# A change to a kernel

A Trainium2 kernel in raw Bass. Each change is traced through the code before it is run; then its result is given, and at the end why.

## The inputs

The reference program's inputs, by name, type and shape:

~~~text
x: float32 [4, 1024, 256]
ctx_1024: float32 [4, 64, 256]
g_xattn: float32 [1]
g_ffn: float32 [1]
L0_xattn_Wq: float32 [256, 256]
L0_xattn_Wk: float32 [256, 256]
L0_xattn_Wv: float32 [256, 256]
L0_xattn_gru_wih: float32 [768, 256]
L0_xattn_gru_whh: float32 [768, 256]
L0_xattn_gru_bih: float32 [768]
L0_xattn_gru_bhh: float32 [768]
L0_xattn_slot_norm_w: float32 [256]
L0_xattn_input_norm_w: float32 [256]
L0_ffn_gate_w: float32 [16, 256]
L0_ffn_up_w: float32 [16, 1024, 256]
L0_ffn_up_b: float32 [16, 1024]
L0_ffn_gw: float32 [16, 1024, 256]
L0_ffn_gb: float32 [16, 1024]
L0_ffn_down_w: float32 [16, 256, 1024]
L0_ffn_down_b: float32 [16, 256]
L0_ffn_sh_gate_w: float32 [512, 256]
L0_ffn_sh_up_w: float32 [512, 256]
L0_ffn_sh_down_w: float32 [256, 512]
~~~

## The kernel

This version passes the check below. Parts that the changes do not touch are left out, as marked.

~~~python
import concourse.bass as bass
from concourse import mybir
from contextlib import ExitStack
F32 = mybir.dt.float32
F32R = mybir.dt.float32r
F16 = mybir.dt.float16
I32 = mybir.dt.int32
U32 = mybir.dt.uint32
ALU = mybir.AluOpType
ACT = mybir.ActivationFunctionType
AX = mybir.AxisListType.X
P = 128
GROUP = 512
BLK = GROUP // P
RSQRT_MAGIC = 0x5F3759DF
class Steps:
    def __init__(self, eng, sem, done=0):
        self.eng, self.sem, self.n = eng, sem, done
# ... lines 19 to 33 left out
def flamingo_kernel(nc, x, ctx_tok, tanh_in, wq, wk_t, wv_t, wih_t, whh_t, vectors, gate_t,
                    w_expert, gate_b, up_b, down_b, w_shared, out):
    T, D = x.shape
    M = ctx_tok.shape[0]
    B = 4
    MB = M // B
    KC = D // P
    G = T // GROUP
    PAIRS = B // 2
    GPP = G // PAIRS
    ITERS = 3
# ... lines 45 to 47 left out
    NB = GPP * BLK
    LOW = 32
    NR = LOW + NB
# ... lines 51 to 70 left out
    with ExitStack() as whole:
        def ps(name, shape, dt=F32):
            return whole.enter_context(nc.psum_tensor(name, shape, dt))
        def sem(name):
            return whole.enter_context(nc.semaphore(name))
        START = 16512
        class Region:
            def __init__(self, start, end):
                self.at, self.end = START + start, START + end
            def __call__(self, name, shape, dt=F32):
                size = 2 if dt == F16 else 4
                for n in shape[1:]:
                    size *= n
                tile = nc.alloc_sbuf_tensor_at(name, shape, dt, offset=self.at)
                self.at += -(-size // 32) * 32
                assert self.at <= self.end, (name, self.at - self.end)
                return tile
        fixed = Region(0, 544 + 98304)
        ident = fixed("ident", [P, P])
        tanh_g = fixed("tanh_g", [P, 2])
        slots = fixed("slots", [P, KC, T])
        slots_hi = fixed("slots_hi", [P, KC, T], F32R)
        slots_lo = fixed("slots_lo", [P, KC, T], F32R)
        O = 544
        END = O + 212288
        att = Region(O + 98304, O + 154624)
# ... lines 97 to 105 left out
        const = Region(O + 212096, END)
# ... lines 107 to 112 left out
        loop = Region(O + 154624, O + 212096)
# ... lines 114 to 141 left out
        before_end = Region(O + 98304, O + 105472)
        same_e = before_end("same_e", [P, P])
        before = before_end("before", [P, P])
# ... lines 145 to 148 left out
        sh_place = Region(O + 123904, O + 148480)
        sh_lo = sh_place("sh_lo", [P, FS, WCOL], F32R)
        sh_full = Region(O + 123904, O + 148480)("sh_full", [P, FS, WCOL])
        sh_hi = sh_place("sh_hi", [P, FS, WCOL], F32R)
        work = Region(O + 181248, O + 197632)("work", [P, 8, GROUP])
        small_place = Region(O + 208896, O + 212096)
# ... lines 155 to 175 left out
        after_gru = Region(O + 105472, O + 123904)
        hid_hi = after_gru("hid_hi", [P, FS, GROUP], F32R)
        hid_lo = after_gru("hid_lo", [P, FS, GROUP], F32R)
        b_gate = after_gru("b_gate", [P, E, FE])
        b_up = after_gru("b_up", [P, E, FE])
        ids_sb = after_gru("ids_sb", [P, E // BLK, BW], U32)
        after_state = Region(O + 148480, O + 181248)
        raw = after_state("raw", [P, FE, WCOL])
        silu = after_state("silu", [P, 2, GROUP])
        hid = after_state("hid", [P, 2, GROUP])
        after_attn = Region(O + 197632, O + 208896)
        got = after_attn("got", [P, BLK, ROW])
# ... lines 188 to 197 stand in the diff
        tok_h = lists("tok_h", [P, NW, E], F16)
        HALF_S = T * 4
        w_lo = tuple(Region(O + 32768 + i, O + 32768 + i + HALF_S)(f"w_lo{j}", [P, HALF_F, WCOL], F32R)
                     for j, i in enumerate((HALF_S, 0)))
        w_hi = tuple(Region(O + 65536 + i, O + 65536 + i + HALF_S)(f"w_hi{j}", [P, HALF_F, WCOL], F32R)
                     for j, i in enumerate((HALF_S, 0)))
        rows_place = Region(O, O + 8192)
        xt_hi = rows_place("xt_hi", [P, KC, GROUP], F32R)
        xt_lo = rows_place("xt_lo", [P, KC, GROUP], F32R)
        b_down = Region(O + 181248, O + 197632)("b_down", [P, E, D])
        side = ps("side", [P, 2, 512])
# ... lines 209 to 239 left out
        def turn_group(tile, banks):
            for blk in range(BLK):
                for k in range(KC):
                    last = nc.tensor.transpose(banks[:, k, blk * P:(blk + 1) * P], tile[:, blk, k * P:(k + 1) * P],
                                               ident[:, :])
            last.then_inc(t_x, 1)
        def first_low(dve, g):
            sl = slice(g * GROUP, (g + 1) * GROUP)
            dve.wait_ge(s_hi, g + 1)
            nc.vector.tensor_tensor(slots_lo[:, :, sl], slots[:, :, sl], slots_hi[:, :, sl].bitcast(F32),
                                    ALU.subtract).then_inc(s_lo, 1)
        with ExitStack() as setup:
            first = Region(O + 154624, O + 212096)
# ... lines 253 to 314 left out
            def _(act):
# ... lines 316 to 324 left out
                nc.scalar.activation(whh_hi[:, :, :], whh_sb[:, :, :], ACT.Copy).then_inc(a_whi, 1)
                for i, dst in enumerate((kp_t, vp_t)):
                    act.wait_ge(m_w, i + 1)
                    nc.scalar.activation(dst[:, :, :], banks[1 + i], ACT.Copy).then_inc(e_w, 1)
# ... lines 329 to 332 left out
                for k in range(KC):
                    last = nc.scalar.activation(kq_f[:, k, :], banks[0][:, k * M:(k + 1) * M], ACT.Copy,
# ... lines 335 to 338 left out
                for b in range(B):
                    lo = (b % 2) * MB
                    nc.scalar.activation(kq_hi[:, :, b, lo:lo + MB], kq_f[:, :, b * MB:(b + 1) * MB],
                                         ACT.Copy).then_inc(a_whi, 1)
                act.wait_ge(c_pool, C_PICK)
                for r in (0, LOW):
                    nc.scalar.activation(pick_group[r:r + NB, :, :], pick_f[:, :, :], ACT.Copy)
                for n in range(2 * PAIRS):
                    act.wait_ge(m_w, 4 + n)
                    nc.scalar.activation(vw_f[:, n // 2, (n % 2) * W:(n % 2 + 1) * W], banks[vw_bank[n]][:, 0:W],
                                         ACT.Copy).then_inc(e_w, 1)
                act.wait_ge(e_w, 3 + 2 * PAIRS)
                for b in range(2):
                    nc.scalar.activation(vw_hi[rows_of(b), :, b, :], vw_f[rows_of(b), :, :], ACT.Copy).then_inc(a_whi, 1)
                for g in range(G1):
                    act.wait_ge(s_s0, g + 1)
                    sl = slice(g * GROUP, (g + 1) * GROUP)
                    nc.scalar.activation(slots_hi[:, :, sl], slots[:, :, sl], ACT.Copy).then_inc(s_hi, 1)
# ... lines 357 to 360 left out
            def _(pool):
                nc.gpsimd.memset(ident[:, :], 0.0).then_inc(c_pool, 1)
# ... lines 363 to 367 left out
                nc.gpsimd.affine_select(out=ident[:, :], in_=ident[:, :], compare_op=ALU.not_equal, fill=1.0,
                                        base=0, pattern=[[-1, P]], channel_multiplier=1).then_inc(c_pool, 1)
# ... lines 370 to 379 left out
                for j in (*range(GPP), *range(LOW // BLK, LOW // BLK + GPP)):
                    nc.gpsimd.affine_select(out=own_block[:, :, :], in_=own_block[:, :, :], compare_op=ALU.not_equal,
                                            fill=1.0, base=-BLK * j, pattern=[[-1, BLK], [0, P]],
                                            channel_multiplier=1).then_inc(c_pool, 1)
                    n += 1
                    pool.wait_ge(c_pool, n)
                for h in range(2):
                    part = pick_f[:, h, :].rearrange("p (b m) -> p b m", b=2)
                    for sign, base in ((1, -BLK * h), (-1, BLK * h + BLK - 1)):
                        nc.gpsimd.affine_select(out=part, in_=part, compare_op=ALU.is_ge, fill=0.0, base=base,
                                                pattern=[[-sign * 2 * BLK, 2], [0, MB]],
                                                channel_multiplier=sign).then_inc(c_pool, 1)
# ... lines 392 to 396 left out
                nc.gpsimd.tensor_tensor(whh_lo[:, :, :], whh_sb[:, :, :], whh_hi[:, :, :].bitcast(F32),
                                        ALU.subtract).then_inc(p_wlo, 1)
                for b in range(B):
                    lo = (b % 2) * MB
                    pool.wait_ge(a_whi, 2 + b)
                    nc.gpsimd.tensor_tensor(kq_lo[:, :, b, lo:lo + MB], kq_f[:, :, b * MB:(b + 1) * MB],
                                            kq_hi[:, :, b, lo:lo + MB].bitcast(F32), ALU.subtract).then_inc(p_wlo, 1)
# ... lines 404 to 407 left out
            def _(pe):
                pe.wait_ge(c_pool, 11)
                pe.wait_ge(v0, V_PN)
                for t in range(M // P):
                    for k in range(KC):
                        last = nc.tensor.transpose(banks[0][:, k * M + t * P:k * M + (t + 1) * P],
                                                   ctx_sb[:, t, k * P:(k + 1) * P], ident[:, :])
# ... lines 415 to 446 left out
            def _(dve):
# ... lines 448 to 469 left out
                def normalise(g):
                    for t in range(g * BLK, (g + 1) * BLK):
                        nc.vector.tensor_scalar(xs[:, t, :], xs[:, t, :], mv[:, t, 0:1], rstd[:, t:t + 1],
                                                ALU.subtract, ALU.mult).then_inc(n_x, 1)
# ... lines 474 to 488 left out
                for b in range(2):
                    dve.wait_ge(a_whi, 1 + B + b + 1)
                    dve.wait_ge(z_vw, 1)
                    nc.vector.tensor_tensor(vw_lo[rows_of(b), :, b, :], vw_f[rows_of(b), :, :],
                                            vw_hi[rows_of(b), :, b, :].bitcast(F32), ALU.subtract).then_inc(v_wlo, 1)
# ... lines 494 to 497 left out
        with ExitStack() as main:
# ... lines 499 to 536 left out
            LAST = ITERS - 1
            RUN_UNITS = ITERS * UNITS
            TURN = LAST * UNITS + 2 * GPP
# ... lines 540 to 545 left out
            hg = work[:, 0:4, :].rearrange("p a t -> p (a t)").rearrange("p (s b d) -> p s b d", b=BLK, d=D)
# ... lines 547 to 564 left out
            HOT_K = HOT_A // KC
            hot_a0 = digits(work[:, :, :].rearrange("p a b -> p (a b)"), AW)
            hot_a1 = slots[:, :, 0:HOT_K].bitcast(F16).rearrange("p k (w n e) -> p k w n e", n=AW, e=BLK)
            hot_b0 = digits(flat_raw[:, 0:HOT_B], BW)
            hot_b1 = (digits(flat_raw[:, HOT_B:HOT_B + HOT_B // 2], BW), digits(flat_got[:, 0:HOT_B // 2], BW))
            assert HOT_B * 3 // 2 <= HALF_F * WCOL and HOT_B // 2 <= BLK * ROW and HOT_K <= G_BIS * GROUP
            l_sh, l_gw = sem("l_sh"), sem("l_gw")
            l_xg = [sem(f"l_xg{i}") for i in range(2)]
            w_rows = [sem(f"w_rows{i}") for i in range(2)]
            p2 = sem("p2")
            t_tok, t_h = sem("t_tok"), sem("t_h")
# ... lines 576 to 583 stand in the diff
            v_cnt, m_cnt, v_bis = sem("v_cnt"), sem("m_cnt"), sem("v_bis")
            v_tot, m_tot, v_slot, t_slot = sem("v_tot"), sem("m_tot"), sem("v_slot"), sem("t_slot")
            v_one, v_hot, m_ids, v_ids, w_ids = (sem(n) for n in ("v_one", "v_hot", "m_ids", "v_ids", "w_ids"))
            v_lo = sem("v_lo")
            l_b, l_bd = sem("l_b"), sem("l_bd")
            p_out, p_step, p_sums = sem("p_out"), sem("p_step"), sem("p_sums")
            g_add = sem("scattered")
            t_xt, a_xt, v_xt, v_wt = sem("t_xt"), sem("a_xt"), sem("v_xt"), sem("v_wt")
            a_w, v_w = sem("a_w"), sem("v_w")
            k_g, k_u, k_silu, k_hid, k_hi, k_lo, k_dn = (sem(f"k_{n}") for n in ("g", "u", "silu", "hid", "hi", "lo", "dn"))
            k_out, k_yo = sem("k_out"), sem("k_yo")
            def group_of(g):
                return slice(g * GROUP, (g + 1) * GROUP)
            def x_of(g):
                return x_ring[:, g % 2, :, :]
            def x_loaded(g):
                return l_xg[g % 2], 16 * (g // 2 + 1)
            def turned(banks):
                return banks.rearrange("p k (b q) -> p b k q", q=P)
            def slot_banks(g):
# ... lines 604 to 612 stand in the diff
                return wide[:, f % 2 * 2, :]
            def up_bank(f):
                return wide[:, f % 2 * 2 + 1, :]
            OWN_LO = G_BIS * FS + LAG
            def plus_x1(engine, g):
                yv = y[:, :, :].rearrange("p b (k q) -> p k b q", k=KC)
                x1 = slots[:, :, bass.ds(g * GROUP, GROUP)].rearrange("p k (b q) -> p k b q", q=P)
                engine.tensor_tensor(yv, yv, x1, ALU.add).then_inc(p_y, 1)
            def count_mm():
                return nc.tensor.matmul(small[:, 0:1], same_e[:, :], cnt[:, :], start=True, stop=True)
            def half_slice(h):
# ... lines 624 to 626 left out
            def _(sp):
# ... lines 628 to 645 left out
                def store_h(g):
# ... lines 647 to 650 left out
                    sp.dma_start(hrows[g], hg[:, g % 2, :, :]).then_inc(w_rows[g % 2], 16)
# ... lines 652 to 705 left out
            def _(pool):
# ... lines 707 to 719 left out
                with pool.Fori(0, ITERS - 1) as it:
                    for g in range(G):
# ... lines 722 to 729 left out
                        nc.gpsimd.tensor_tensor(slots_lo[:, :, sl], slots[:, :, sl], slots_hi[:, :, sl].bitcast(F32),
                                                ALU.subtract).then_inc(s_lo, 1)
                def iota_select(dst, src, op, fill, base):
                    nc.gpsimd.affine_select(out=dst[:, :], in_=src[:, :], compare_op=op, fill=fill, base=base,
                                            pattern=[[1, P]], channel_multiplier=-1).then_inc(p2, 1)
                def shared_lo(f):
                    pool.wait_ge(a_sh, f + 1)
                    nc.gpsimd.tensor_tensor(sh_lo[:, f, :], sh_full[:, f, :], sh_hi[:, f, :].bitcast(F32),
                                            ALU.subtract).then_inc(p_sh, 1)
                pool.wait_ge(m_x, TURN)
                pool.wait_ge(v_alo, 2 * PAIRS * ITERS)
# ... lines 741 to 756 stand in the diff
                pool.wait_ge(p2, 2)
                nc.gpsimd.tensor_copy(gw_hi[:, :, P - E:P], gw_f[:, :, :]).then_inc(p_gw, 1)
                pool.wait_ge(p_gw, 1)
                nc.gpsimd.tensor_tensor(gw_lo[:, :, P - E:P], gw_f[:, :, :], gw_hi[:, :, P - E:P].bitcast(F32),
                                        ALU.subtract).then_inc(p_gw, 1)
                for n in range(1 - G, G):
                    pool.wait_ge(p2, 3 + n + G - 1)
                    iota_select(same_e, same_e, ALU.not_equal, 1.0, -E * n)
                pool.wait_ge(p2, 3 + 2 * G - 1)
                iota_select(before, same_e, ALU.is_ge, 0.0, -1)
                nc.gpsimd.iota(part_i[:, :], pattern=[[0, 1]], base=0, channel_multiplier=1).then_inc(p2, 1)
                nc.gpsimd.iota(four_i[:, :, :], pattern=[[0, BW], [1, BLK]], base=0, channel_multiplier=0).then_inc(p2, 1)
                nc.gpsimd.iota(tok_i[:, :], pattern=[[P, BLK], [GROUP, G]], base=-HALF_T,
                               channel_multiplier=1).then_inc(p2, 1)
                pool.wait_ge(p2, 3 + 2 * G + 3)
                nc.gpsimd.tensor_copy(tok_f[:, :], tok_i[:, :]).then_inc(p2, 1)
                def hidden_lo(n, f):
                    pool.wait_ge(a_hid, n + 3)
                    nc.gpsimd.tensor_tensor(hid_lo[:, f % FS, :], hid[:, f % 2, :], hid_hi[:, f % FS, :].bitcast(F32),
                                            ALU.subtract).then_inc(p_lo, 1)
# ... lines 777 to 829 left out
            def _(pe):
                def gru_unit(it, pair, g4, c, between=None):
# ... lines 832 to 838 left out
                    def from_slots(out, f, stop):
                        n = 0
                        for k in range(KC):
                            for w, s in ((whh_hi, slots_hi), (whh_hi, slots_lo), (whh_lo, slots_hi)):
# ... lines 843 to 877 left out
                def scores(s, pair, split_before, first=False):
                    if not first:
                        pe.wait_ge(v_attn, 2 * s)
                    for h in range(2):
# ... lines 882 to 884 left out
                        for b in range(2):
                            sl = tokens(pair, 2 * b + h)
                            for k in range(KC):
                                for w, x_ in ((kq_hi, slots_hi), (kq_hi, slots_lo), (kq_lo, slots_hi)):
# ... lines 889 to 892 left out
                def turn_rms(s):
                    pe.wait_ge(v_rmsd, s + 1)
                    nc.tensor.transpose(rms_b[:, 0:P], rms_parts[:, :], ident[:, :]).then_inc(m_rmst, 1)
# ... lines 896 to 908 left out
                def turn_rec(s):
                    pe.wait_ge(v_recd, s + 1)
                    nc.tensor.transpose(rms_b[:, 0:P], rec_parts[:, :], ident[:, :]).then_inc(m_rect, 1)
# ... lines 912 to 916 left out
                def half_iteration(it, pair, softmax, more):
                    s = 2 * it + pair + 1
                    first_run = G * it + GPP * pair + G
                    gru_unit(it, pair, 0, 0)
                    gru_unit(it, pair, 0, 1)
# ... lines 922 to 925 left out
                    gru_unit(it, pair, 1, 0, (lambda: spread_rms(s, 0)) if softmax else None)
                    if softmax:
                        spread_rms(s, 1)
                    gru_unit(it, pair, 1, 1)
                    if more:
                        sum_squares(pe, first_run, pair, 0, (v_ms, s + 1))
                    gru_unit(it, pair, 2, 0, (lambda: column_sums(s)) if softmax else None)
                    if softmax:
                        turn_rec(s)
                    gru_unit(it, pair, 2, 1, (lambda: spread_rec(s)) if softmax else None)
                    if more:
                        sum_squares(pe, first_run + 1, pair, 1, (v_ms, s + 1))
                    gru_unit(it, pair, 3, 0)
                    gru_unit(it, pair, 3, 1)
# ... lines 940 to 964 left out
                def turn_slots(g, *free):
                    pe.wait_ge(v_new, LAST * G + g + 2)
                    for wait in free:
                        pe.wait_ge(*wait)
                    for b in range(BLK):
                        for k in range(KC):
                            c0 = g * GROUP + b * P
                            last = nc.tensor.transpose(slot_banks(g)[:, k, b * P:(b + 1) * P], slots[:, k, c0:c0 + P],
                                                       ident[:, :])
                    last.then_inc(t_tok, 1)
                def turn_h(g, *free):
                    if g < G - 1:
                        pe.wait_ge(a_norm, g + 1)
                    else:
                        pe.wait_ge(v_norm, 1)
                    for wait in free:
# ... lines 981 to 989 stand in the diff
                    sl = group_of(g)
                    c0 = P - E - g * E
                    n = 0
                    for k in range(KC):
                        for w, h in ((gw_hi, slots_hi), (gw_hi, slots_lo), (gw_lo, slots_hi)):
                            n += 1
                            last = nc.tensor.matmul(logit[:, :], w[:, k, c0:c0 + P], h[:, k, sl],
                                                    start=(g == 0 and n == 1), stop=(g == G - 1 and n == 3 * KC))
                    return last
                def into_hidden(n, g, f, between=None):
                    sl = bass.ds(g * GROUP, GROUP)
                    for bank, s_m, s_v, c in ((gate_bank(f), m_g, a_silu, 0), (up_bank(f), m_u, v_hid, 2)):
                        pe.wait_ge(s_v, n + 1)
                        m = 0
                        for k in range(KC):
# ... lines 1005 to 1007 left out
                            for w, h in ((sh_hi, slots_hi), (sh_hi, slots_lo), (sh_lo, slots_hi)):
# ... lines 1009 to 1012 left out
                def out_of_hidden(n, g, f, low=None):
                    pe.wait_ge(*((p_lo, n + 3) if low is None else (v_lo, low - OWN_LO + 1)))
                    if f == 0:
                        pe.wait_ge(a_y, g + 1)
                    for b in range(BLK):
                        tok = slice(b * P, (b + 1) * P)
                        for m, (h, w) in enumerate(((hid_hi, sh_hi), (hid_lo, sh_hi), (hid_hi, sh_lo))):
                            last = nc.tensor.matmul(down[:, b // 2, (b % 2) * D:(b % 2 + 1) * D], h[:, f, tok],
                                                    w[:, f, 4 * P:6 * P], start=(f == 0 and m == 0 and b % 2 == 0),
                                                    stop=(f == FS - 1 and m == 2), skip_group_check=True)
                    last.then_inc(m_dn, 1)
                def body(g, f, between=None, low=None):
                    n = g * FS + f
                    into_hidden(n + LAG, g + (f + LAG) // FS, (f + LAG) % FS, between)
                    out_of_hidden(n, g, f, low)
                def late_body(g, f):
                    n = g * FS + f
                    body(g, f, low=n if n >= OWN_LO else None)
                def count_product(u):
                    pe.wait_ge(v_cnt, u + 1)
# ... lines 1033 to 1044 stand in the diff
                gru_unit(LAST, 1, 0, 1)
                turn_slots(2, (v_x1, 1))
                turn_slots(3, (v_x1, 2))
                gru_unit(LAST, 1, 1, 0)
                gru_unit(LAST, 1, 1, 1)
# ... lines 1050 to 1078 stand in the diff
                router(6)
                router(7).then_inc(m_log, 1)
                pe.wait_ge(p2, 3 + 2 * G)
                pe.wait_ge(p_sh, FS)
                into_hidden(0, 0, 0)
                into_hidden(1, 0, 1)
                pe.wait_ge(a_sg, 1)
                for c in range(BLK):
                    last = nc.tensor.transpose(logit[:, c * P:(c + 1) * P], sg[:, c * P:(c + 1) * P], ident[:, :])
                last.then_inc(t_score, 1)
                with pe.Fori(0, G_BIS) as g:
# ... lines 1090 to 1103 left out
                for c in range(BLK):
                    last = nc.tensor.transpose(logit[:, c * P:(c + 1) * P], slot[:, c * P:(c + 1) * P], ident[:, :])
                last.then_inc(t_slot, 1)
                late_body(G_BIS, 3)
                def token_ids(i):
                    pe.wait_ge(v_hot, i + 1)
                    for q in range(E // BLK):
                        for w in range(HW):
# ... lines 1112 to 1117 left out
                            last = nc.tensor.matmul(small[:, q * BW * BLK:(q + 1) * BW * BLK],
# ... lines 1119 to 1121 left out
                                                    stop=(i == HALVES - 1 and w == HW - 1), skip_group_check=True)
# ... lines 1123 to 1134 left out
                def turn_rows(e):
                    pe.wait_ge(g_in_, 16 * BLK * (e + 1))
                    for k in range(KC):
                        for j in range(BLK):
                            last = nc.tensor.transpose(exps[:, k, j * P:(j + 1) * P], got[:, j, k * P:(k + 1) * P],
                                                       ident[:, :])
# ... lines 1141 to 1154 left out
                def out_of_expert(e, f):
# ... lines 1156 to 1160 left out
                    for j in range(BLK):
                        tok = slice(j * P, (j + 1) * P)
                        for m, (h, w) in enumerate(((hid_hi, w_hi), (hid_lo, w_hi), (hid_hi, w_lo))):
                            last = nc.tensor.matmul(edown[:, j // 2, (j % 2) * D:(j % 2 + 1) * D], h[:, f % RING, tok],
                                                    w[f // HALF_F][:, f % HALF_F, 4 * P:6 * P], start=(f == 0 and m == 0 and j % 2 == 0),
                                                    stop=(f == FE - 1 and m == 2), skip_group_check=True)
# ... lines 1167 to 1196 left out
                def out_of_last(e, m):
# ... lines 1198 to 1202 left out
                    for j in range(2):
                        tok = slice(j * P, (j + 1) * P)
                        for i, (x_, w) in enumerate(((hid_hi, w_hi), (hid_lo, w_hi), (hid_hi, w_lo))):
                            last = nc.tensor.matmul(edown[:, h, j * D:(j + 1) * D], x_[:, f % RING, tok],
                                                    w[f // HALF_F][:, f % HALF_F, 4 * P:6 * P],
                                                    start=(f == 0 and i == 0 and j == 0),
                                                    stop=(f == FE - 1 and i == 2), skip_group_check=True)
# ... lines 1210 to 1222 left out
            def _(act):
                def gru_unit(it, pair, g4, c, scales=None, meanwhile=(), after=()):
                    u = it * UNITS + (pair * GPP + g4) * 2 + c
                    act.wait_ge(v_q, u + 2)
                    act.wait_ge(m_r, u + 1)
                    nc.scalar.activation(tr[:, c, :], gate_r[:, :], ACT.Tanh, bias=half_b_rz[:, c:c + 1],
                                         scale=0.5).then_inc(a_r, 1)
                    act.wait_ge(m_z, u + 1)
                    nc.scalar.activation(tz[:, g4 % 2, c, :], gate_z[:, :], ACT.Tanh, bias=half_b_rz[:, 2 + c:3 + c],
                                         scale=0.5).then_inc(a_z, 1)
                    if scales is not None:
                        scales()
                    act.wait_ge(m_h, u + 1)
                    nc.scalar.activation(hb[:, c, :], gate_h[:, :], ACT.Identity, bias=half_b_hn[:, c:c + 1],
                                         scale=0.5).then_inc(a_h, 1)
                    for step in meanwhile:
                        step()
                    act.wait_ge(v_pre, u + 2)
                    nc.scalar.activation(nn[:, c, :], pre[:, :], ACT.Tanh, bias=b_xn[:, c:c + 1]).then_inc(a_n, 1)
                    for step in after:
                        step()
                def slots_high(it, pair, g4):
                    act.wait_ge(v_new, it * G + pair * GPP + g4 + 2)
                    sl = tokens(pair, g4)
                    nc.scalar.activation(slots_hi[:, :, sl], slots[:, :, sl], ACT.Copy).then_inc(s_hi, 1)
                def copy_rms(s, h, first=False):
# ... lines 1249 to 1251 left out
                    nc.scalar.activation(rms_c[:, h, :], rms_b[:, :], ACT.Copy).then_inc(a_rms, 1)
# ... lines 1253 to 1256 left out
                def attention_hi(s, h):
                    act.wait_ge(v_attn, 2 * s + h + 1)
                    nc.scalar.activation(rms_c[:, h, :].bitcast(F32R), expo[:, h * GROUP:(h + 1) * GROUP],
                                         ACT.Copy).then_inc(a_attn, 1)
                def half_iteration(it, pair, softmax, more=True):
                    s = 2 * it + pair + 1
                    def high(g4):
                        return (lambda: slots_high(it, pair, g4),) if more else ()
# ... lines 1265 to 1270 left out
                    gru_unit(it, pair, 0, 0, None, (last_high,) if softmax else ())
                    gru_unit(it, pair, 0, 1)
                    if softmax:
                        gru_unit(it, pair, 1, 0, lambda: copy_rms(s, 0), high(0), (lambda: copy_rms(s, 1),))
                        gru_unit(it, pair, 1, 1, None, (lambda: exponentials(s),))
                    else:
                        gru_unit(it, pair, 1, 0, None, high(0))
                        gru_unit(it, pair, 1, 1)
                    gru_unit(it, pair, 2, 0, None, high(1))
                    gru_unit(it, pair, 2, 1, None, tuple((lambda h=h: attention_hi(s, h)) for h in range(2)) if softmax else ())
                    gru_unit(it, pair, 3, 0, None, high(2))
                    gru_unit(it, pair, 3, 1)
# ... lines 1283 to 1291 left out
                def first_slots(g):
                    sl = slice(g * GROUP, (g + 1) * GROUP)
                    act.wait_ge(t_x, g + 1)
                    nc.scalar.activation(slots[:, :, sl], turn_banks1(g), ACT.Copy).then_inc(s_s0, 1)
# ... lines 1296 to 1312 left out
                def shared_hi(f):
                    act.wait_ge(l_sh, 16)
                    nc.scalar.activation(sh_hi[:, f, :], sh_full[:, f, :], ACT.Copy).then_inc(a_sh, 1)
                def normalise_x1(g):
                    act.wait_ge(v_ln, CHAIN_OF[g] + 1)
                    if g >= 2:
                        act.wait_ge(w_rows[g % 2], 16 * (g // 2))
                        act.wait_ge(t_h, g - 1)
                    else:
                        act.wait_ge(d_attn[g], DMA_ATTN * PAIRS * ITERS)
                    for b in range(BLK):
                        t = g * BLK + b
                        last = nc.scalar.activation(hg[:, g % 2, b, :].rearrange("p (k q) -> p k q", k=KC),
                                                    slots[:, :, t * P:(t + 1) * P], ACT.Identity,
                                                    bias=shift2[:, t:t + 1], scale=rstd2[:, t:t + 1])
                    last.then_inc(a_norm, 1)
# ... lines 1329 to 1337 stand in the diff
                    nc.scalar.activation(silu[:, f % 2, :], gate_bank(f), ACT.Silu).then_inc(a_silu, 1)
                    act.wait_ge(v_hid, n + 3)
                    act.wait_ge(m_dn, n + 1)
                    nc.scalar.activation(hid_hi[:, f % FS, :], hid[:, f % 2, :], ACT.Copy).then_inc(a_hid, 1)
                def scale_sums(g):
                    act.wait_ge(m_dn, (g + 2) * FS)
                    act.wait_ge(w_y, 16 * g + 1)
                    nc.scalar.activation(y[:, :, :].rearrange("p b d -> p (b d)"),
                                         down[:, :, :].rearrange("p a c -> p (a c)"), ACT.Copy,
                                         scale=tanh_g[:, 1:2]).then_inc(a_y, 1)
                act.sem_inc(a_silu, 2)
                act.sem_inc(a_hid, 2)
                act.sem_inc(a_y, 1)
                act.sem_inc(w_y, 1)
                act.sem_inc(k_silu, 2)
                act.sem_inc(k_hi, 2)
                def steps(*todo):
                    return tuple((lambda step=step, g=g: step(g)) for step, g in todo)
                gru_unit(LAST, 1, 0, 0)
                gru_unit(LAST, 1, 0, 1, None, steps((shared_hi, 0), (shared_hi, 1)))
# ... lines 1358 to 1372 stand in the diff
                high(7)
                act.wait_ge(m_log, 1)
                nc.scalar.activation(sg[:, :], logit[:, :], ACT.Sigmoid).then_inc(a_sg, 1)
                nc.scalar.preload_act_table(ACT.Silu)
                hidden(0, 0)
                act.wait_ge(t_score, 1)
                nc.scalar.activation(score_t[:, :], logit[:, :], ACT.Copy).then_inc(a_score, 1)
                hidden(1, 1)
                def split(e, f):
                    if f % HALF_F == 0:
                        act.wait_ge(l_w[f // HALF_F], 16 * (e + 1))
                    act.wait_ge(k_dn, e * FE + f + 1)
                    nc.scalar.activation(w_hi[f // HALF_F][:, f % HALF_F, :], raw[:, f, :], ACT.Copy).then_inc(a_w, 1)
# ... lines 1386 to 1404 left out
                def rows_hi(e):
                    act.wait_ge(t_xt, e + 1)
                    nc.scalar.activation(xt_hi[:, :, :], exps[:, :, :], ACT.Copy).then_inc(a_xt, 1)
                def expert(e, more):
                    for f in range(FE):
# ... lines 1410 to 1421 left out
                        nc.scalar.activation(hid_hi[:, f % RING, :], hid[:, f % 2, :], ACT.Copy).then_inc(k_hi, 1)
# ... lines 1423 to 1431 left out
                for m in range(2 * FE):
# ... lines 1433 to 1441 left out
                    nc.scalar.activation(hid_hi[:, f % RING, 0:2 * P], hid[:, f % 2, 0:2 * P], ACT.Copy).then_inc(k_hi, 1)
            @block.vector
            def _(dve):
                def gru_group(it, pair, g4, first=(), second=()):
                    g = it * G + pair * GPP + g4
                    sl = tokens(pair, g4)
                    for c, between in enumerate((first, second)):
                        u = it * UNITS + (pair * GPP + g4) * 2 + c
                        dve.wait_ge(a_r, u + 2)
                        dve.wait_ge(a_h, u + 2)
                        nc.vector.scalar_tensor_tensor(pre[:, :], tr[:, c, :], 1.0, hb[:, c, :], ALU.add,
                                                       ALU.mult).then_inc(v_q, 1)
                        dve.wait_ge(v_q, u + 3)
                        dve.wait_ge(m_x, u + 1)
                        nc.vector.tensor_tensor(pre[:, :], pre[:, :], gate_x[:, :], ALU.add).then_inc(v_pre, 1)
                        for step in between:
                            step()
                    dve.wait_ge(a_n, u + 1)
                    nc.vector.tensor_tensor(dif[:, :, :], slots[:, :, sl], nn[:, :, :], ALU.subtract).then_inc(v_mix, 1)
                    dve.wait_ge(v_mix, 2 * g + 1)
                    dve.wait_ge(a_z, u + 2)
                    nc.vector.scalar_tensor_tensor(dif[:, :, :], tz[:, g4 % 2, :, :], 1.0, dif[:, :, :], ALU.add,
                                                   ALU.mult).then_inc(v_mix, 1)
                    dve.wait_ge(v_mix, 2 * g + 2)
                    nc.vector.scalar_tensor_tensor(slots[:, :, sl], dif[:, :, :], 0.5, nn[:, :, :], ALU.mult,
                                                   ALU.add).then_inc(v_new, 1)
# ... lines 1468 to 1481 left out
                def two_parts(parts, full, v_high, count, v_done):
                    high, low = parts[:, 0:NB].bitcast(F32R), parts[:, LOW:NR].bitcast(F32R)
                    nc.vector.tensor_copy(high, full[:, :]).then_inc(v_high, 1)
                    dve.wait_ge(v_high, count)
                    nc.vector.tensor_tensor(low, full[:, :], parts[:, 0:NB], ALU.subtract).then_inc(v_done, 1)
# ... lines 1487 to 1527 left out
                def attention_lo(s, h):
                    dve.wait_ge(a_attn, 2 * s + h + 1)
                    nc.vector.tensor_tensor(expo[:, half_of(h)].bitcast(F32R), expo[:, half_of(h)], rms_c[:, h, :],
                                            ALU.subtract).then_inc(v_alo, 1)
                def half_iteration(it, pair, softmax):
                    s = 2 * it + pair + 1
                    if not softmax:
                        for g4 in range(GPP):
                            gru_group(it, pair, g4)
                        return
                    gru_group(it, pair, 0, (), (lambda: token_rms(s, 1 - pair), lambda: spread_steps(s)))
                    gru_group(it, pair, 1, (lambda: scale_scores(s, 0), lambda: scale_scores(s, 1), lambda: maximum(s)),
                              (lambda: token_sum(s),))
                    csum_reciprocal(s)
                    gru_group(it, pair, 2, (lambda: spread_reciprocal(s), lambda: attention_half(s, 0),
                                            lambda: attention_half(s, 1)))
                    gru_group(it, pair, 3, (lambda: attention_lo(s, 0), lambda: attention_lo(s, 1)))
# ... lines 1545 to 1570 left out
                for g in range(G1, G):
                    sl = slice(g * GROUP, (g + 1) * GROUP)
                    dve.wait_ge(s_s0, g + 1)
                    if g < G - 1:
                        nc.vector.tensor_copy(slots_hi[:, :, sl], slots[:, :, sl]).then_inc(s_hi, 1)
# ... lines 1576 to 1581 left out
                def add_x(g):
                    dve.wait_ge(t_tok, g + 1)
                    dve.wait_ge(*x_loaded(g))
                    for k in range(KC):
                        last = nc.vector.scalar_tensor_tensor(
                            slots[:, k, group_of(g)].rearrange("p (b q) -> p b q", q=P),
# ... lines 1588 to 1594 left out
                def chain(q):
                    first, last = CHAINS[q][0] * BLK, (CHAINS[q][-1] + 1) * BLK
                    own = slice(first, last)
                    dve.wait_ge(v_st, last)
                    for t in range(first, last):
                        st.add(nc.vector.bn_aggr(mv2[:, t, :], stats2[:, t, :]))
                    st.wait()
                    st.do(nc.vector.tensor_scalar(var2[:, own], mv2[:, own, 1], LN_EPS, None, ALU.add))
                    rsqrt_steps(nc.vector, st.do, rstd2[:, own], var2[:, own], rtmp2[:, own])
                    nc.vector.scalar_tensor_tensor(shift2[:, own], mv2[:, own, 0], -1.0, rstd2[:, own], ALU.mult,
                                                   ALU.mult).then_inc(v_ln, 1)
                def first_x1(*groups):
                    for g in groups:
                        add_x(g)
                        statistics(g)
                dve.sem_inc(v_hid, 2)
                dve.sem_inc(k_out, 1)
# ... lines 1612 to 1620 stand in the diff
                dve.wait_ge(w_rows[g % 2], 16 * (g // 2))
                dve.wait_ge(t_h, g - 1)
                for t in range(g * BLK, (g + 1) * BLK):
                    last = nc.vector.tensor_scalar(
# ... lines 1625 to 1634 stand in the diff
                st.add(nc.vector.memset(ones[:, :], 1.0))
                st.do(nc.vector.memset(cand[:, :], 1 << 29))
                dve.wait_ge(p2, 3 + 2 * G + 4)
                st.add(nc.vector.tensor_copy(own_e[:, :, :], four_i[:, :, :]))
                st.do(nc.vector.tensor_scalar(part_i[:, :], part_i[:, :], BLK - 1, None, ALU.bitwise_and))
                st.do(nc.vector.tensor_copy(part_f[:, :], part_i[:, :]))
                st.add(nc.vector.tensor_scalar(own_e[:, :, :], own_e[:, :, :], part_f[:, :], None, ALU.is_equal))
                dve.wait_ge(p_bit, 1)
                dve.wait_ge(a_sg, 1)
                def bisect_count(u):
                    nc.vector.tensor_scalar(slot[:, :], sg[:, :], cand[:, 0:1].bitcast(F32), 0.0, ALU.is_ge, ALU.add,
# ... lines 1646 to 1672 left out
                def own_low(n):
                    dve.wait_ge(a_hid, n + 3)
                    nc.vector.tensor_tensor(hid_lo[:, n % FS, :], hid[:, n % 2, :], hid_hi[:, n % FS, :].bitcast(F32),
                                            ALU.subtract).then_inc(v_lo, 1)
# ... lines 1677 to 1760 left out
                def split(e, f):
                    dve.wait_ge(a_w, e * FE + f + 1)
                    nc.vector.tensor_tensor(w_lo[f // HALF_F][:, f % HALF_F, :], raw[:, f, :],
                                            w_hi[f // HALF_F][:, f % HALF_F, :].bitcast(F32), ALU.subtract).then_inc(v_w, 1)
# ... lines 1765 to 1773 left out
                def rows_lo(e):
                    dve.wait_ge(a_xt, e + 1)
                    nc.vector.tensor_tensor(xt_lo[:, :, :], exps[:, :, :], xt_hi[:, :, :].bitcast(F32),
                                            ALU.subtract).then_inc(v_xt, 1)
# ... lines 1778 to 1799 left out
                def expert(e, more):
                    for f in range(FE):
# ... lines 1802 to 1813 left out
                        nc.vector.tensor_tensor(hid_lo[:, f % RING, :], hid[:, f % 2, :],
                                                hid_hi[:, f % RING, :].bitcast(F32), ALU.subtract).then_inc(k_lo, 1)
# ... lines 1816 to 1838 left out
                for m in range(2 * FE):
# ... lines 1840 to 1848 left out
                    nc.vector.tensor_tensor(hid_lo[:, f % RING, 0:2 * P], hid[:, f % 2, 0:2 * P],
                                            hid_hi[:, f % RING, 0:2 * P].bitcast(F32), ALU.subtract).then_inc(k_lo, 1)
# ... lines 1851 to 1903 left out
~~~

## The check

Each version is built for the chip and then run in the instruction-level simulator with its race detector on. The run must end, and the outputs must be finite and agree with the reference within bounds. A version can fail by a data race, a semaphore race, a deadlock, NaN or inf, wrong values, a read of memory that it has not written, or a refusal by the build. The simulator fills memory that was never written with NaN and refuses most reads of bytes that still belong to an earlier tile.

## Change 1, to the kernel above

~~~diff
--- before.py
+++ after.py
@@ -188,10 +188,8 @@
         y = after_attn("y", [P, BLK, D])
         score_t = after_attn("score_t", [P, GROUP])
         parts_end = Region(O + 208128, O + 208896)
-        neg_i = parts_end("neg_i", [P, P], F32R)
         bit_i = parts_end("bit_i", [P, 32], I32)
         bit_f = parts_end("bit_f", [P, 32])
-        neg_f = Region(O + 103296, O + 105472)("neg_f", [P, P])
         lists = Region(O + 32768, O + 32768 + GPP * GROUP * 4)
         hi_f = lists("hi_f", [P, GROUP], F16)
         lo_f = lists("lo_f", [P, GROUP], F16)
@@ -576,8 +574,8 @@
             v2 = sem("v2")
             v_x1, v_st, v_ln, a_norm, v_norm = (
                 sem(n) for n in ("v_x1", "v_st", "v_ln", "a_norm", "v_norm"))
-            a_hh, m_sub, a_hlo, v_hlo = sem("a_hh"), sem("m_sub"), sem("a_hlo"), sem("v_hlo")
-            p_gw, p_sh, a_sh, p_neg, p_bit = (sem(n) for n in ("p_gw", "p_sh", "a_sh", "p_neg", "p_bit"))
+            a_hh, v_hlo = sem("a_hh"), sem("v_hlo")
+            p_gw, p_sh, a_sh, p_bit = (sem(n) for n in ("p_gw", "p_sh", "a_sh", "p_bit"))
             m_log, a_sg, t_score, a_score, w_score = (sem(n) for n in ("m_log", "a_sg", "t_score", "a_score", "w_score"))
             m_g, m_u, a_silu, v_hid, a_hid, p_lo = (sem(n) for n in ("m_g", "m_u", "a_silu", "v_hid", "a_hid", "p_lo"))
             m_dn, a_y, p_y = sem("m_dn"), sem("a_y"), sem("p_y")
@@ -604,9 +602,8 @@
                 return (down, side, down, side, down, down, down, wide[:, 2:4, :])[g]
             def h_banks(g):
                 return (side, side, side, down, down, wide[:, 0:2, :], down, wide[:, 2:4, :])[g]
-            SUB_PE = 5
             def h_low_done(g):
-                return (a_hlo, g + 1) if g < SUB_PE else (v_hlo, g - SUB_PE + 1)
+                return v_hlo, g + 1
             CHAINS = ((0, 1, 2), (3, 4), (5, 6), (7,))
             CHAIN_OF = (0, 0, 0, 1, 1, 2, 2, 3)
             def gate_bank(f):
@@ -741,16 +738,10 @@
                 nc.gpsimd.memset(gw_hi[:, :, :].bitcast(F32), 0.0).then_inc(p2, 1)
                 nc.gpsimd.memset(gw_lo[:, :, :].bitcast(F32), 0.0).then_inc(p2, 1)
                 nc.gpsimd.memset(same_e[:, :], 0.0).then_inc(p2, 1)
-                nc.gpsimd.memset(neg_f[:, :], 0.0).then_inc(p_neg, 1)
                 for u in range(32):
                     nc.gpsimd.memset(bit_f[:, u:u + 1], float(1 << (29 - u)) if u < 30 else 0.0)
                     last = nc.gpsimd.memset(bit_i[:, u:u + 1], 1 << (28 - u) if u < 29 else 0)
                 last.then_inc(p_bit, 1)
-                pool.wait_ge(p_neg, 1)
-                nc.gpsimd.affine_select(out=neg_f[:, :], in_=neg_f[:, :], compare_op=ALU.not_equal, fill=-1.0,
-                                        base=0, pattern=[[-1, P]], channel_multiplier=1).then_inc(p_neg, 1)
-                pool.wait_ge(p_neg, 2)
-                nc.gpsimd.tensor_copy(neg_i[:, :], neg_f[:, :]).then_inc(p_neg, 1)
                 for f in range(FS):
                     shared_lo(f)
                 pool.wait_ge(l_gw, 16)
@@ -981,9 +972,8 @@
                         pe.wait_ge(*wait)
                     for b in range(BLK):
                         for k in range(KC):
-                            last = nc.tensor.matmul(h_banks(g)[:, k, b * P:(b + 1) * P], hg[:, g % 2, b, k * P:(k + 1) * P],
-                                                    ident[:, :], start=(b == 0), stop=(b == BLK - 1), is_transpose=True,
-                                                    skip_group_check=True)
+                            last = nc.tensor.transpose(h_banks(g)[:, k, b * P:(b + 1) * P], hg[:, g % 2, b, k * P:(k + 1) * P],
+                                                       ident[:, :])
                     last.then_inc(t_h, 1)
                 def router(g):
                     pe.wait_ge(*h_low_done(g))
@@ -1033,12 +1023,6 @@
                     count_mm().then_inc(m_cnt, 1)
                 pe.sem_inc(m_dn, FS)
                 pe.sem_inc(k_dn, FE)
-                def subtract_hi(g):
-                    pe.wait_ge(a_hh, g + 1)
-                    for k in range(KC):
-                        last = nc.tensor.matmul(h_banks(g)[:, k, :], neg_i[:, :], slots_hi[:, k, group_of(g)],
-                                                start=False, stop=True, skip_group_check=True)
-                    last.then_inc(m_sub, 1)
                 turn_slots(0, (v_attn, 2 * PAIRS * ITERS))
                 turn_slots(1)
                 gru_unit(LAST, 1, 0, 0)
@@ -1050,29 +1034,24 @@
                 turn_slots(4, (v_x1, 3))
                 gru_unit(LAST, 1, 2, 0)
                 turn_h(0, (v_x1, 4))
-                pe.wait_ge(p_neg, 3)
-                gru_unit(LAST, 1, 2, 1, lambda: subtract_hi(0))
+                gru_unit(LAST, 1, 2, 1)
                 turn_slots(5, (v_x1, 5))
-                turn_h(1, (a_hlo, 1))
-                gru_unit(LAST, 1, 3, 0, lambda: subtract_hi(1))
-                turn_h(2, (a_hlo, 2))
+                gru_unit(LAST, 1, 3, 0, lambda: turn_h(1, (v_hlo, 1)))
                 def middle():
-                    subtract_hi(2)
                     turn_slots(6, (v_x1, 6))
+                    turn_h(2, (v_hlo, 2))
                 gru_unit(LAST, 1, 3, 1, middle)
                 turn_h(3, (v_x1, 7))
                 pe.wait_ge(p_gw, 2)
-                pe.wait_ge(a_hlo, 3)
+                pe.wait_ge(v_hlo, 3)
                 router(0)
                 router(1)
-                subtract_hi(3)
                 router(2)
                 turn_slots(7, (a_h, RUN_UNITS + 1), (v_pre, RUN_UNITS + 1))
-                turn_h(4, (a_hlo, 4))
+                turn_h(4, (v_hlo, 4))
                 router(3)
-                subtract_hi(4)
                 turn_h(5, (a_r, RUN_UNITS + 1), (a_z, RUN_UNITS + 1))
-                turn_h(6, (a_hlo, 5))
+                turn_h(6, (v_hlo, 5))
                 turn_h(7, (v_x1, 8))
                 router(4)
                 router(5)
@@ -1329,9 +1308,6 @@
                 def high(g):
                     act.wait_ge(t_h, g + 1)
                     nc.scalar.activation(slots_hi[:, :, group_of(g)], h_banks(g)[:, :, :], ACT.Copy).then_inc(a_hh, 1)
-                def low(g):
-                    act.wait_ge(m_sub, g + 1)
-                    nc.scalar.activation(slots_lo[:, :, group_of(g)], h_banks(g)[:, :, :], ACT.Copy).then_inc(a_hlo, 1)
                 def hidden(n, f):
                     act.wait_ge(m_g, n + 1)
                     act.wait_ge(v_hid, n + 1)
@@ -1358,15 +1334,15 @@
                 gru_unit(LAST, 1, 1, 0, None, steps((shared_hi, 2), (shared_hi, 3)))
                 gru_unit(LAST, 1, 1, 1, None, (), steps((normalise_x1, 0)))
                 gru_unit(LAST, 1, 2, 0, None, steps((normalise_x1, 1)), steps((high, 0), (normalise_x1, 2)))
-                gru_unit(LAST, 1, 2, 1, None, steps((low, 0)), steps((high, 1), (normalise_x1, 3)))
-                gru_unit(LAST, 1, 3, 0, None, steps((low, 1)), steps((high, 2), (normalise_x1, 4)))
-                gru_unit(LAST, 1, 3, 1, None, steps((low, 2)))
+                gru_unit(LAST, 1, 2, 1)
+                gru_unit(LAST, 1, 3, 0, None, (), steps((high, 1), (normalise_x1, 3)))
+                gru_unit(LAST, 1, 3, 1)
+                high(2)
+                normalise_x1(4)
                 high(3)
                 normalise_x1(5)
-                low(3)
+                high(4)
                 normalise_x1(6)
-                high(4)
-                low(4)
                 high(5)
                 high(6)
                 nc.scalar.preload_act_table(ACT.Sigmoid)
@@ -1612,9 +1588,15 @@
                 dve.sem_inc(k_hid, 2)
                 gru_group(LAST, 1, 0, (lambda: first_x1(0, 1),), (lambda: first_x1(2),))
                 gru_group(LAST, 1, 1, (lambda: first_x1(3), lambda: chain(0)))
-                gru_group(LAST, 1, 2, (lambda: first_x1(4), lambda: chain(1)), (lambda: first_x1(5),))
-                gru_group(LAST, 1, 3, (lambda: first_x1(6), lambda: chain(2)))
+                def h_low(g):
+                    dve.wait_ge(a_hh, g + 1)
+                    nc.vector.tensor_tensor(slots_lo[:, :, group_of(g)], h_banks(g)[:, :, :],
+                                            slots_hi[:, :, group_of(g)].bitcast(F32), ALU.subtract).then_inc(v_hlo, 1)
+                gru_group(LAST, 1, 2, (lambda: first_x1(4), lambda: chain(1)), (lambda: h_low(0), lambda: first_x1(5)))
+                gru_group(LAST, 1, 3, (lambda: first_x1(6), lambda: chain(2)), (lambda: h_low(1),))
+                h_low(2)
                 first_x1(7)
+                h_low(3)
                 chain(3)
                 g = G - 1
                 dve.wait_ge(v_ln, len(CHAINS))
@@ -1625,10 +1607,8 @@
                         hg[:, g % 2, t % BLK, :].rearrange("p (k q) -> p k q", k=KC), slots[:, :, t * P:(t + 1) * P],
                         rstd2[:, t:t + 1], shift2[:, t:t + 1], ALU.mult, ALU.add)
                 last.then_inc(v_norm, 1)
-                for g in range(SUB_PE, G):
-                    dve.wait_ge(a_hh, g + 1)
-                    nc.vector.tensor_tensor(slots_lo[:, :, group_of(g)], h_banks(g)[:, :, :],
-                                            slots_hi[:, :, group_of(g)].bitcast(F32), ALU.subtract).then_inc(v_hlo, 1)
+                for g in range(4, G):
+                    h_low(g)
                 for i in range(2):
                     dve.wait_ge(w_rows[i], 16 * G // 2)
                 dve.wait_ge(t_h, G)
~~~

### Trace

1. The diff in order.
- SBUF: `neg_i` (512 B a partition) leaves `parts_end`, and `neg_f` goes. `bit_i` moves to the start of that region.
- Semaphores `m_sub`, `a_hlo` and `p_neg` go; `v_hlo` stays. `h_low_done(g)` becomes `(v_hlo, g + 1)` for all groups.
- Pool: the memset, `affine_select` and copy of the negated identity go, with two `p_neg` waits.
- PE: `turn_h` uses `nc.tensor.transpose` in place of a matmul with `is_transpose`. `subtract_hi` and its calls go. `turn_h(1)` and `turn_h(2)` move into `between` callbacks of units (3,0) and (3,1). The frees now name `v_hlo`.
- ACT: `low` goes; `high(1)` to `high(4)` and `normalise_x1(3)` to `(6)` are reordered.
- DVE: `h_low(0..7)` is added. 0 and 1 sit in the second callbacks of groups 2 and 3, 2 and 3 after the groups, and 4 to 7 at the end.

2. Space. `parts_end` spans 208896 - 208128 = 768 B. The old contents were 512 + 128 + 128 = 768; the new ones are 256. This fits. The memsets of `bit_i` and `bit_f` still write them before `p_bit`. Removing the Pool block changes no `p2` count, since it incremented only `p_neg`, and the only printed PE wait on `p_neg` is removed.

3. Are the operands of `h_low` legal? It reads one PSUM tensor (`h_banks(g)`) and one SBUF tensor (`slots_hi`), and writes SBUF. The Trainium skill's page "PSUM — Partial Sum Buffer" allows VectorE at most one tensor input from PSUM, which holds. The F32R output matches the former loop for groups 5 to 7, and `dve.wait_ge(a_hh, g + 1)` puts the ACT reader of the same banks first. Its shapes are `[P, KC, GROUP]` throughout.

4. Does the transpose form matter? `subtract_hi` accumulated onto the transposed data with `start=False`, and that use is gone. Every block of the new transposes is written once and nothing adds to it, so cleared bits harm no later sum in `turn_h`.

5. Bank reuse. `side` carries h 0, 1 and 2. `turn_h(1)` waits `(v_hlo, 1)` and `turn_h(2)` waits `(v_hlo, 2)`; each follows the DVE read of the preceding group, and that read follows the ACT read through `a_hh`. `down` carries h3, freed from slots 6 by `(v_x1, 7)`; then h4 after `(v_hlo, 4)`; then h6 after `(v_hlo, 5)`. `wide[:, 0:2]` carries h5 after the last unit's `a_r` and `a_z`. `wide[:, 2:4]` carries slots 7 and then h7 after `(v_x1, 8)`. The same-bank orders are closed, provided the waits can be met.

6. First trip for progress. PE runs `turn_h(0, (v_x1, 4))` before unit (2,1). ACT runs `high(0)` after unit (2,0), giving `a_hh` = 1. DVE runs `h_low(0)` after the `v_pre` of unit (2,1), giving `v_hlo` = 1. PE must have finished unit (2,1) for that, and it has nothing new inside that unit. It then issues `turn_slots(5)`, which feeds `first_x1(5)`. No cycle.

7. Middle trip. Inside unit (3,0), `turn_h(1, (v_hlo, 1))` needs `v_hlo` = 1, from the preceding unit on DVE, and `a_norm` = 2, from ACT unit (2,0). Both come without unit (3,0). ACT runs `high(1)` after its own (3,0), with `t_h` = 2, giving `a_hh` = 2. `normalise_x1(3)` needs `v_ln` = 2 from `chain(1)` in group 2, and `t_h` = 2. This trip goes through.

8. Last trip inside a unit: PE `gru_unit(LAST, 1, 3, 1, middle)`. `middle` issues `turn_slots(6, (v_x1, 6))` and then `turn_h(2, (v_hlo, 2))`. The first needs `add_x(5)`, done in group 2, and the v_new count of group 6, reached at the end of group 2. It sets `t_tok` = 7, which releases `first_x1(6)` in DVE's first callback of group 3. DVE goes on to `chain(2)` and then to unit (3,1).

9. Who gives `v_hlo` = 2? Only `h_low(1)`, in `gru_group(LAST, 1, 3, ..., (lambda: h_low(1),))`. In `gru_group` the callbacks run under `for step in between`, after these lines for the same unit: `dve.wait_ge(a_r, u + 2)`, `dve.wait_ge(a_h, u + 2)`, `dve.wait_ge(m_x, u + 1)` and the add that increments `v_pre`. So `h_low(1)` comes after DVE has consumed all of unit (3,1)'s gates. With ITERS = 3 and GPP = 4 (two units a group, eight a half), this is the last recurrent unit.

10. Can PE deliver those gates before `middle` returns? ACT in unit (3,1) waits `m_r`, then `m_z`, then `m_h`, each at `u + 1`, in queue order before it increments `a_h`. DVE also needs `m_x` at `u + 1`. If any one of the four gate products is issued after `between`, then `v_pre` of (3,1) cannot happen. PE stands at `v_hlo >= 2`, DVE at `a_r`, `a_h` or `m_x`, and ACT at one of the gate waits, or `a_h` is done and DVE alone waits for `m_x`.

11. Where does `between` run? The body of PE's `gru_unit` is left out. The printed uses say that it is inside the unit. `half_iteration` passes `spread_rms(s, 0)` as `between` and calls `spread_rms(s, 1)` plainly after the same unit. Likewise `column_sums(s)` is passed in, and `turn_rec(s)` follows outside. On ACT the matching `scales` step, `copy_rms(s, 0)`, sits between the z and h activations. A callback after every product would be the same as a plain call. So at least one product follows it, and step 10 covers whichever one it is.

12. Did the earlier `middle` carry the same dependency? It held `subtract_hi(2)`, which waited `a_hh` = 3, from ACT's `high(2)` after unit (3,0). That did not reach DVE's unit (3,1). The wait for `v_hlo` = 2 is new. No initial increment of `v_hlo` is printed, and one would make `router(0)`'s `(v_hlo, 1)` wrong.

13. The rest, briefly. After the units, `h_low(2)` needs `high(2)`, which needs `turn_h(2)`. `h_low(3)` needs `turn_h(3)`, which waits `(v_x1, 7)`, met by then. `first_x1(7)` needs `turn_slots(7)`, after `router(2)`, whose wait is `v_hlo` = 3, given before `first_x1(7)`. These would run if unit (3,1) ended.

14. Weighing. Bank order, operands, space and the tail waits close. The wait for `v_hlo` = 2 inside PE's unit (3,1) depends on DVE finishing the pre-activation of that unit, which depends on PE finishing it. The cycle holds on every schedule, with only the left-out place of `between` as a reservation. The forecast is a deadlock.

Verdict before the run: it deadlocks (chance of passing: 6 in 100).

### Result

The version deadlocked.

~~~text
DeadlockException: Deadlock detected!
simulate(): machine quiescent with 43 timeline(s) still parked — deadlock:
  core 0 I-2568: parked on SemWait { wait: SyncWait { sync_type: semaphore, id: 200, ant_name: Some("v_hlo"), wait_mode: sem_ge_imm, wait_value: Some(2), wait_reg: None }, receive_overhead_ns: 29 }
  core 0 I-4661: parked on SemWait { 
~~~

## Trying a fix

Steps 9 and 10 found it: I-2568's wait for `v_hlo` at 2 fits `turn_h(2, (v_hlo, 2))` inside unit (3,1); the rest is cut. `h_low(1)` must precede that unit's `v_pre`; its source, `high(1)`, needs only (3,0), so the first callback serves and keeps `middle`.

~~~diff
--- before.py
+++ after.py
@@ -1594,5 +1594,5 @@
                                             slots_hi[:, :, group_of(g)].bitcast(F32), ALU.subtract).then_inc(v_hlo, 1)
                 gru_group(LAST, 1, 2, (lambda: first_x1(4), lambda: chain(1)), (lambda: h_low(0), lambda: first_x1(5)))
-                gru_group(LAST, 1, 3, (lambda: first_x1(6), lambda: chain(2)), (lambda: h_low(1),))
+                gru_group(LAST, 1, 3, (lambda: first_x1(6), lambda: h_low(1), lambda: chain(2)))
                 h_low(2)
                 first_x1(7)
~~~

After `v_pre` of (3,0), ACT can finish that unit and run `high(1)`; `turn_slots(6)` precedes `turn_h(2)`, so `first_x1(6)` and `h_low(1)` both complete and release PE without unit (3,1). Counts, banks and space stay. The later waits up to `v_hlo` = 8 trace through. The remaining risk is the left-out SP order of loads and stores, or a race that the deadlock hid. A pass is likely. Chance of passing: 83 in 100.

The patched version passed the check.

The run confirms that the moved `h_low(1)` ends the deadlock and that no other failure was behind it; the patched version was not run on a chip. The patch cures the fault and keeps all of the change. DVE now waits for `a_hh` at 2 before `chain(2)`, which does not itself need `high(1)`; its part of unit (3,1) already waited for an `a_r` that ACT gives after `high(1)`. "`h_low(1)` must precede" holds only while `turn_h(2)` stays inside the unit; issuing it afterwards, untested, would also break the cycle.

## Why change 1 failed

The rule comes from the code: a queue's later instruction cannot satisfy a wait that an earlier one on that queue depends on. Before the change, `middle` waited on `a_hh`, which ACT supplied after unit (3,0), so PE asked DVE for nothing past that unit there. A chip would hang too: the cycle is in the emitted waits (chip not run).

The trace in hindsight. Steps 8 to 11 decided it, with step 12 showing that the wait is new. Step 9 says too much in one place: before `h_low(1)` DVE has not consumed all of the unit's gates, since it waits for `a_z` and reads `tz` only after the callbacks. The z product is needed all the same, for the reason in step 10: ACT waits for `m_z` before it increments `a_h`. Step 11 rested on the left-out body of PE's `gru_unit`, inferring the position of `between` from `spread_rms` and `copy_rms`. The deadlock supports that at least one product follows the callback, without showing which. The patched version keeps the rest of the change and passes, which supports the closings in steps 2 to 7 and 13 in the simulator.

To carry over. When a wait is added to a queue or moved on it, find the instruction that supplies its count and check that its engine can reach it without anything that the waiting queue issues after the wait, directly or through other queues. Here these were the products that the PE unit issues after the callback.
